# A change to a kernel

A Trainium2 kernel in raw Bass. Each change is traced through the code before it is run; then its result is given, and at the end why.

## The inputs

From the reference program:

~~~python
kernel_name = 'mk_gnn_resnorm_d4_gnn_r16_52c12a'
~~~

The reference program's inputs, by name, type and shape:

~~~text
x: float32 [6250, 32]
src: int32 [200000]
dst: int32 [200000]
edge_attr_16: float32 [200000, 16]
edge_attr_2: float32 [200000, 2]
edge_attr_32: float32 [200000, 32]
L0_gnn_eps: float32 [1]
L1_gnn_beta: float32 [1]
L2_gnn_weight: float32 [25, 32, 32]
L2_gnn_root_weight: float32 [32, 32]
L2_gnn_bias: float32 [32]
L3_gnn_edge_W: float32 [5, 16, 8]
L3_gnn_edge_b: float32 [5, 8]
L3_gnn_pre_W: float32 [5, 4, 24, 8]
L3_gnn_pre_b: float32 [5, 4, 8]
L3_gnn_post_W: float32 [5, 4, 32, 8]
L3_gnn_post_b: float32 [5, 4, 8]
L3_gnn_lin_W: float32 [5, 32, 32]
L3_gnn_lin_b: float32 [5, 32]
~~~

## The kernel

This version passes the check below. Parts that the changes do not touch are left out, as marked.

~~~python
from contextlib import ExitStack
import concourse.bass as bass
from concourse import mybir
F32 = mybir.dt.float32
I32 = mybir.dt.int32
BF16 = mybir.dt.bfloat16
F16 = mybir.dt.float16
ALU = mybir.AluOpType
ACT = mybir.ActivationFunctionType
AXX = mybir.AxisListType.X
NN = 6250
NC = 49
NP = 128 * NC
E = 200000
J = 1568
NE = 128 * J
C = 56
NCH = J // C
H = 14
NG = J // H
GR = 7
# ... lines 22 to 29 stand in the diff
C1 = 28
N1 = J // C1
class Chain:
    def __init__(self, sem):
        self.sem, self.n = sem, 0
    def up(self, instruction):
        self.n += 1
        return self.n
class Named:
    def __init__(self, make, tag, names, ended=()):
        self.sems, self.base = {}, {}
        free = list(ended)
        for n in names.split():
            self.sems[n], self.base[n] = free.pop(0) if free else (make(f"{tag}_{n}"), 0)
    def __getitem__(self, name):
        return self.sems[name]
    def at(self, name, value):
        return self.sems[name], self.base[name] + value
    def over(self, **ended):
        return [(self.sems[n], self.base[n] + v) for n, v in ended.items()]
def program(nc, x, src, dst, ea16, ea2, ea32, eps, beta, w2, root2, bias2,
            eW, eb, pW, pb, poW, pob, lW, lb, out):
    ctx = ExitStack()
    with ctx:
        ctx.enter_context(nc.allow_non_contiguous_dma(reason="small weights, flags and index rows"))
        def sem(name):
            return ctx.enter_context(nc.semaphore(name))
        def dram(name, shape, dt=F32):
            return nc.dram_tensor(name, shape, dt, kind="Internal").ap()
        def sb(st, name, shape, dt=F32):
            return st.enter_context(nc.sbuf_tensor(name, shape, dt))
# ... lines 61 to 77 left out
        ps = [ctx.enter_context(nc.psum_tensor(f"ps{i}", [128, 512], F32)) for i in range(4)]
        psv = ctx.enter_context(nc.psum_tensor("psv", [128, 2048], F32))
        ps += [psv[:, 512 * i:512 * i + 512] for i in range(4)]
# ... lines 81 to 83 left out
        iot = sb(ctx, "iot", [128, 128], BF16)
# ... lines 85 to 92 left out
        X = sb(ctx, "X", [128, NC, 32])
# ... lines 94 to 111 left out
        hpb = sb(ctx, "hpb", [128, J], BF16)
        ramp = sb(ctx, "ramp", [128, PG])
        bigs = sb(ctx, "bigs", [128, 2])
# ... lines 115 to 185 left out
        class Fix:
            def __init__(self, st_, tag):
# ... lines 188 to 192 left out
                self.row = sb(st_, tag + "row", [128, 64])
                self.row2 = sb(st_, tag + "row2", [128, 64])
        with ExitStack() as ph:
            E0 = [sb(ph, f"l0e{i}", [128, C, 32]) for i in range(2)]
            O0 = [sb(ph, f"l0o{i}", [128, C, 32]) for i in range(2)]
            F0 = Fix(ph, "f0")
        l0.close()
        with ExitStack() as ph:
# ... lines 201 to 208 left out
            ev = sb(ph, "l1e", [128, C1])
# ... lines 210 to 262 left out
        with ExitStack() as ph:
            XC = sb(ph, "xc", [128, NC, 32])
            QN = sb(ph, "qn", [128, PG * PH, 32])
            PN = RX
            G3 = [sb(ph, f"l3g{i}", [128, C, 32]) for i in range(2)]
# ... lines 268 to 274 stand in the diff
            XT = [OF[i][0:32, :, :].rearrange("p a b -> p (a b)")[:, 0:896].rearrange("p (a b) -> p a b", b=128)
                  for i in range(2)]
            QR = [O3[1][:, 0:50, :].rearrange("p a b -> p (a b)")[:, 1600 * i:1600 * i + 1600].rearrange(
                "p (a b) -> p a b", b=32) for i in range(2)]
# ... lines 279 to 285 stand in the diff
        s_dst, s_src, s_x = sem("dst_loaded"), sem("src_loaded"), sem("x_loaded")
        s_a32, s_a16, s_a2 = sem("a32_loaded"), sem("a16_loaded"), sem("a2_loaded")
        s_pads, s_zeroed = sem("pad_rows_stored"), sem("starts_zeroed")
        od = Named(sem, "order", "vec keys sum")
        met, met_sort = sem("all_met"), sem("all_met_in_sort")
        RANK = ("split oh used cnted base first p_oh at m1 hist cs csr lk red lb0 lb1 rows_t rows_c rows_w0 rows_w1")
        ra, rb, rd = Named(sem, "sorted", RANK), Named(sem, "bysrc", RANK), Named(sem, "bydst", "oh used cnted base first")
        def ranked(r):
            return r.over(split=1, oh=NG, used=NG, cnted=2, base=1, first=1, p_oh=NG, at=NG, m1=NG, hist=J + 1, cs=J,
                          csr=J, lk=NG, red=2 * NG, lb0=8 * NG, lb1=8 * NG, rows_t=13, rows_c=13, rows_w0=112,
                          rows_w1=96)
        sk = Named(sem, "sortkeys", "keys vec")
        so = Named(sem, "reorder", "pl0 pl1 packed ql0 ql1 unpacked qs0 qs1", ranked(ra))
        ss = Named(sem, "scattered", "sc0 sc1")
        sg = Named(sem, "seg", "vec keys pe pt out")
        sh = Named(sem, "segsrc", "vec keys pe pt out", sg.over(vec=2, keys=32, pe=1, pt=2, out=1))
        s_srcs, s_xin = sem("srcs_here"), sem("x_here")
        vec = sem("vector_chain")
        f_ = Named(sem, "fix", "row lastT carry carryT new back")
        ngs = [sem(f"node_rows_{g}") for g in range(NGR)]
        s_np = sem("node_places")
        ln = Named(sem, "norm", "var root")
        z0 = Named(sem, "l0", "g0 g1 e0 e1 added relu scan o0 o1")
        z1 = Named(sem, "l1", "sq root tab hat tabd hatd g0 g1 g2 k0 starts s0 s1 fill score ev em prod scan o0 o1 "
                              "cells celld sent0 sent1 row lastT fa fea fb feb carry carryT ma mea fixed")
        w3 = Named(sem, "w3", "zero loaded mm made", rd.over(oh=NG, used=NG, cnted=2, base=1))
# ... lines 312 to 318 stand in the diff
                   + z1.over(root=2, tab=2, hat=1, tabd=16, hatd=16, s0=16 * 28, s1=16 * 28, fill=N1, score=2 * N1,
                             ev=N1, em=N1, prod=N1, scan=N1, o0=16 * 28, o1=16 * 28, cells=16, celld=512,
                             lastT=2, fa=1, fea=1, fb=1, feb=1, carry=2, carryT=2))
        def meet(e, k):
            e.sem_inc(met, 1)
# ... lines 324 to 341 left out
        def consts_v(e, vc):
# ... lines 343 to 345 left out
            vc.up(e.tensor_copy(iot[:, :], ioti[:, :]).then_inc(vec, 1))
# ... lines 347 to 357 left out
        def inputs_sp(e):
# ... lines 359 to 365 left out
            e.dma_start(bcol[:, 0:1], eps.rearrange("(a b) -> a b", a=1).to_broadcast([128, 1])).then_inc(s_x, 16)
            e.dma_start(bcol[:, 1:2], beta.rearrange("(a b) -> a b", a=1).to_broadcast([128, 1])).then_inc(s_x, 16)
# ... lines 368 to 388 left out
        def order_v(e):
            e.memset(o_pl[:, :], -1).then_inc(od["vec"], 1)
            e.wait_ge(od["keys"], 32)
            e.tensor_copy(o_kf[:, :], o_ki[:, :]).then_inc(od["vec"], 1)
            e.tensor_copy(o_pf[:, :], o_pl[:, :]).then_inc(od["vec"], 1)
            e.wait_ge(od["vec"], 3)
            e.tensor_tensor(o_vi[:, 1:J], o_kf[:, 1:J], o_kf[:, 0:J - 1], ALU.is_lt).then_inc(od["vec"], 1)
            e.tensor_tensor(o_vi[:, 0:1], o_kf[:, 0:1], o_pf[:, :], ALU.is_lt).then_inc(od["vec"], 1)
            e.wait_ge(od["vec"], 5)
            e.tensor_reduce(o_vs[:, 0:1], o_vi[:, :], AXX, ALU.add).then_inc(od["vec"], 1)
            e.memset(o_vs[:, 1:2], 1.0).then_inc(od["vec"], 1)
            e.wait_ge(od["sum"], 1)
            e.tensor_scalar(flag[:, :], ps[0][0:1, 0:1], 1.0, None, ALU.min).then_inc(od["vec"], 1)
# ... lines 402 to 426 left out
        def rows_s(e, r, ktb):
            for i in range(13):
# ... lines 429 to 432 left out
                e.copy(ktb[i % 2][0:w, :], ps[i % 2][0:w, 0:128]).then_inc(r["rows_c"], 1)
# ... lines 434 to 438 left out
        def one_hots_v(e, b, g, lob, hib, signal):
            s = g % 2
            e.tensor_tensor(b.AH[s][:, :, :], iot[:, None, 0:NC].to_broadcast([128, H, NC]),
                            hib[:, g * H:(g + 1) * H, None].to_broadcast([128, H, NC]), ALU.is_equal)
            e.tensor_tensor(b.AL[s][:, :, :], iot[:, None, :].to_broadcast([128, H, 128]),
                            lob[:, g * H:(g + 1) * H, None].to_broadcast([128, H, 128]),
                            ALU.is_equal).then_inc(signal, 1)
        def histogram_v(e, vc, r, b, lob, hib, cnt_t, first_t, bank, bank2):
            for g in range(NG):
                if g >= 2:
                    e.wait_ge(r["used"], g - 1)
                one_hots_v(e, b, g, lob, hib, r["oh"])
# ... lines 451 to 464 left out
        def histogram_t(e, r, b, bank, bank2):
            for g in range(NG):
                s = g % 2
                e.wait_ge(r["oh"], g + 1)
# ... lines 469 to 477 left out
        def places_v(e, vc, r, b, lob, hib, pos, lbanks):
            def sums(g):
                s = g % 2
                e.wait_ge(r["lk"], g + 1)
                for k in range(2):
# ... lines 483 to 486 left out
                    with nc.allow_low_precision(reason="integers under 2**24"):
                        e.tensor_reduce(pos[:, g * H + 7 * k:g * H + 7 * k + 7], b.pr[:, :, :], AXX,
                                        ALU.add).then_inc(r["red"], 1)
                    e.wait_ge(r["red"], 2 * g + k + 1)
            for g in range(NG):
# ... lines 492 to 494 left out
                e.tensor_scalar(b.AT[s][:, :, :], b.LB[s][:, :, :], iotp[:, 0:1], None,
                                ALU.is_equal).then_inc(r["at"], 1)
                if g:
                    e.wait_ge(r["m1"], g)
                a = vc.up(e.tensor_tensor(b.EQ[:, :, :], b.LB[s][:, :, :],
                                          lob[:, g * H:(g + 1) * H, None].to_broadcast([128, H, 128]),
                                          ALU.is_equal).then_inc(vc.sem, 1))
                e.wait_ge(vc.sem, a)
                e.tensor_tensor(b.M1[s][:, :, :], b.EQ[:, :, :], trib[:, None, :].to_broadcast([128, H, 128]),
# ... lines 504 to 508 left out
        def places_t(e, r, b, first_t, bank, lbanks):
# ... lines 510 to 512 left out
            for g in range(NG):
                s = g % 2
                e.wait_ge(r["p_oh"], g + 1)
                for j in range(H):
# ... lines 517 to 524 left out
                    if g >= 2:
                        e.wait_ge(r["red"], 2 * (g - 2) + j // 7 + 1)
# ... lines 527 to 534 left out
        def places_s(e, r, b, bank):
            for g in range(NG):
                for j in range(H):
# ... lines 538 to 541 left out
                    e.copy(b.Cs[i % 2][:, :], ps[bank][:, 0:NC]).then_inc(r["cs"], 1)
                yield
        def places_sp(e, r, b):
            for g in range(NG):
# ... lines 546 to 551 left out
                e.dma_start(b.LB[s][:, :, :], KT[g * H:(g + 1) * H, :].rearrange("(o j) p -> o j p", o=1)
                            .to_broadcast([128, H, 128])).then_inc(r[f"lb{s}"], 16)
# ... lines 554 to 873 left out
        def layer0_v(e, vc, src_steps, dst_steps):
            for c in range(NCH):
                s, j0 = c % 2, c * C
# ... lines 877 to 904 left out
        def layer1_g(e):
            e.wait_ge(z1["tabd"], 16)
            for c in range(N1):
                s3, j0 = c % 3, c * C1
# ... lines 909 to 940 left out
        def layer1_sp(e, src_steps):
# ... lines 942 to 945 left out
            for c in range(N1):
                s, j0 = c % 2, c * C1
# ... lines 948 to 995 left out
        def cells_v(e, vc, k):
            j0 = 98 * k
# ... lines 998 to 1023 left out
        def layer1_v(e, vc, src_steps):
# ... lines 1025 to 1040 left out
            for c in range(N1):
                s, s3, j0, n = c % 2, c % 3, c * C1, C1
# ... lines 1043 to 1082 left out
                if c:
                    e.wait_ge(z1["scan"], c)
# ... lines 1085 to 1087 left out
                i.then_inc(z1["scan"], 1)
                e.wait_ge(z1["scan"], c + 1)
# ... lines 1090 to 1094 left out
            b = vc.up(e.tensor_scalar(fe[:, 1, :], wT[0:33, :], -1.0, BIG, ALU.add, ALU.mult).then_inc(vec, 1))
            b = vc.up(e.memset(fe[:, 2, :], -BIG).then_inc(vec, 1))
# ... lines 1097 to 1116 left out
            b = vc.up(e.tensor_scalar(fs[:, 4:5], pe[:, 0:1], -1.0, BIG, ALU.add, ALU.mult).then_inc(vec, 1))
# ... lines 1118 to 1122 left out
            e.wait_ge(z1["row"], 16)
# ... lines 1124 to 1150 left out
        def weights3_s(e):
            e.wait_ge(*w3.at("zero", 2))
            for l in range(5):
# ... lines 1154 to 1164 left out
                e.dma_start(PB[:, l, :], pb[l].rearrange("(o t) f -> o (t f)", o=1)
                            .to_broadcast([128, 32])).then_inc(w3["loaded"], 16)
                e.dma_start(LW[:, l, :], lW[l]).then_inc(w3["loaded"], 16)
                e.dma_start(LB_[:, l, :], lb[l].rearrange("(o f) -> o f", o=1)
                            .to_broadcast([128, 32])).then_inc(w3["loaded"], 16)
                e.dma_start(POB[:, l:l + 1], pob[l].rearrange("t (f o) -> (t f) o", o=1)).then_inc(w3["loaded"], 16)
        def weights3_t(e):
            e.wait_ge(*w3.at("loaded", 16 * N3))
            for l in range(5):
                if l:
                    e.wait_ge(*w3.at("made", 4 * l))
                e.matmul(ps[0][:, 0:32], EWT[:, l, :], PC[:, l, :], start=True, stop=True).then_inc(w3["mm"], 1)
                e.matmul(ps[1][:, 0:32], EB[:, l:l + 1].to_broadcast([8, 128]), PC[:, l, :],
                         start=True, stop=True).then_inc(w3["mm"], 1)
                e.matmul(ps[2][:, 0:32], BO[:, l, :, :].rearrange("a b c -> a (b c)"), LW[:, l, :],
                         start=True, stop=True).then_inc(w3["mm"], 1)
                e.matmul(ps[3][:, 0:32], POB[:, l:l + 1].to_broadcast([32, 128]), LW[:, l, :],
                         start=True, stop=True).then_inc(w3["mm"], 1)
        def weights3_v(e, vc):
# ... lines 1184 to 1188 left out
            for l in range(5):
                e.wait_ge(*w3.at("mm", 4 * l + 1))
                e.tensor_tensor(WR[:, l, :, :], ps[0][:, None, 0:32].to_broadcast([128, 8, 32]),
                                bm[:, :, None].to_broadcast([128, 8, 32]), ALU.mult).then_inc(w3["made"], 1)
                e.wait_ge(*w3.at("mm", 4 * l + 2))
                e.tensor_tensor(C0[:, l, :], ps[1][:, 0:32], PB[:, l, :], ALU.add).then_inc(w3["made"], 1)
                e.wait_ge(*w3.at("mm", 4 * l + 3))
                e.tensor_copy(AO[:, l, :], ps[2][:, 0:32]).then_inc(w3["made"], 1)
                e.wait_ge(*w3.at("mm", 4 * l + 4))
# ... lines 1198 to 1204 left out
        def pick_keys_v(e, vc):
# ... lines 1206 to 1210 left out
            a = vc.up(e.tensor_scalar(q_g[:, :], q_hib[:, :], float(PH), None, ALU.is_ge).then_inc(vec, 1))
# ... lines 1212 to 1218 left out
            vc.up(e.scalar_tensor_tensor(out=hpb[:, :], in0=q_g[:, :], scalar=-float(PH), in1=q_hib[:, :],
                                         op0=ALU.mult, op1=ALU.add).then_inc(vec, 1))
            for g in range(PG):
# ... lines 1222 to 1235 left out
        def turn_t(e):
            for c in range(NCH):
                e.wait_ge(kg[f"e{c % 2}"], 16 * (c // 2 + 1))
                for k in range(7):
                    if c and k in (0, 4):
                        e.wait_ge(kg["c"], 2 * c - 1 + k // 4)
                    x_ = e.transpose(ps[k // 4][:, 128 * (k % 4):128 * (k % 4) + 128],
                                     q_e[c % 2][:, 128 * k:128 * k + 128], ident[:, :])
                    if k in (3, 6):
                        x_.then_inc(kg["t"], 1)
        def turn_s(e):
            for c in range(NCH):
                for h in range(2):
# ... lines 1249 to 1252 left out
                    e.copy(q_et[c % 2][:, 4 * h:4 * h + w, :], ps[h][:, 0:128 * w].rearrange(
                        "p (a b) -> p a b", b=128)).then_inc(kg["c"], 1)
        def layer2_sp(e):
# ... lines 1256 to 1261 left out
            e.dma_start(bb[:, :], bias2.rearrange("(o f) -> o f", o=1).to_broadcast([128, 32])).then_inc(z2["w"], 16)
# ... lines 1263 to 1267 left out
        def layer2_t(e):
# ... lines 1269 to 1273 left out
            for c in range(NC):
                e.wait_ge(*z2.at("xtv", c + 1))
                for k in range(4):
                    if c:
                        e.wait_ge(*z2.at("evv" if k % 2 else "evs", 2 * (c - 1) + k // 2 + 1))
                    e.matmul(ps[2 + k][:, 0:512], XT2[:, c * 128:(c + 1) * 128],
                             w2s[:, 4 * k:4 * k + 4, :, :].rearrange("i a b o -> i (a b o)"),
                             start=True, stop=True).then_inc(z2["mm"], 1)
# ... lines 1282 to 1287 left out
        def layer2_s(e):
            for c in range(NC):
                for k in (0, 2):
                    e.wait_ge(*z2.at("mm", 4 * c + k + 1))
                    if c >= 2:
                        e.wait_ge(*z2.at(f"y{c % 2}", 16 * (c // 2)))
                    e.copy(Yb[c % 2][:, 512 * k:512 * k + 512], ps[2 + k][:, 0:512]).then_inc(z2["evs"], 1)
        def layer2_v(e, vc):
# ... lines 1296 to 1299 left out
            for c in range(NC):
                for k in (1, 3):
                    e.wait_ge(*z2.at("mm", 4 * c + k + 1))
# ... lines 1303 to 1305 left out
                if c % 16 == 15 or c == NC - 1:
                    n = c % 16 + 1
                    e.wait_ge(*z2.at("rmm", c // 16 + 1))
                    e.tensor_tensor(RX[:, c - n + 1:c + 1, :], ps[6][:, 0:32 * n].rearrange("p (a b) -> p a b", b=32),
                                    bb[:, None, :].to_broadcast([128, n, 32]), ALU.add).then_inc(z2["rx"], 1)
        def edges2_sp(e):
# ... lines 1312 to 1315 left out
            for c in range(N1):
                s = c % 2
                e.wait_ge(*z2.at("scan", c + 1))
                e.dma_start(slots(W2, c * C1, C1), O2[s][:, :, :]).then_inc(z2[f"o{s}"], 16)
        def edges2_g(e):
# ... lines 1321 to 1323 left out
            for c in range(N1):
                s3, j0 = c % 3, c * C1
                if c >= 3:
                    e.wait_ge(*z2.at("prod", c - 2))
                for j in range(C1):
                    e.indirect_dma_start(G2[s3][:, j, :, :].rearrange("p a b -> p (a b)"), None, Y,
                                         bass.IndirectOffsetOnAxis(ap=t4[:, j0 + j, 1:2], axis=0)).then_inc(
                        z2[f"g{s3}"], 16)
            e.wait_ge(*z2.at("o0", 16 * (N1 // 2)))
            e.wait_ge(*z2.at("o1", 16 * (N1 // 2)))
# ... lines 1334 to 1338 left out
        def edges2_t(e):
            segments_t(e, sh, pes)
            e.wait_ge(*z2.at("scan", N1))
# ... lines 1342 to 1346 left out
        def edges2_v(e, vc):
# ... lines 1348 to 1356 left out
            for c in range(N1):
                s, s3, j0, n = c % 2, c % 3, c * C1, C1
                fr = t4[:, j0:j0 + n, 2:4].bitcast(F32)
# ... lines 1360 to 1367 left out
                e.tensor_tensor(P2[:, :, :, :], G2[s3][:, :, :, :], wt[:, :, :, None].to_broadcast([128, n, 4, 32]),
# ... lines 1369 to 1377 left out
                if c:
                    e.wait_ge(*z2.at("scan", c))
                for f in range(32):
                    i = e.tensor_tensor_scan(O2[s][:, :, f], ks[:, j0:j0 + n], P2[:, :, 0, f],
                                             O2[1 - s][:, C1 - 1, f:f + 1] if c else 0.0, ALU.mult, ALU.add)
                i.then_inc(z2["scan"], 1)
            e.wait_ge(*z2.at("scan", N1))
# ... lines 1385 to 1389 left out
            for g in range(NGR):
                c0, c1 = GR * g, GR * g + GR
                e.wait_ge(ngs[g], 16 * GR * 3)
                a = vc.up(e.tensor_tensor(nd[:, c0:c1, :], nd[:, c0:c1, :],
                                          stb[:, 0, c0:c1, None].to_broadcast([128, GR, 32]),
# ... lines 1395 to 1401 left out
            e.wait_ge(z1["sq"], 3 * NGR)
        def layer3_g(e):
            for l in range(5):
                e.wait_ge(*z3.at("tq", 16 * NGR * (l + 1)))
                for c in range(NCH):
# ... lines 1407 to 1413 stand in the diff
                e.wait_ge(*z3.at("o0", 16 * (l + 1) * NCH // 2))
                e.wait_ge(*z3.at("o1", 16 * (l + 1) * NCH // 2))
                fix_g_row(e, F3, W3, 64, feq, 2 + l)
                fix_g_back(e, F3, W3, 64, feq, 2 + l)
                node_gather_g(e, O3[0][:, 0:NC, :], W3, lastq)
        def layer3_sp(e):
            def products(l, g):
                e.wait_ge(*z3.at("qn", NGR * l + g + 1))
                e.dma_start(node_view(TQ)[:, GR * g:GR * g + GR, :], QN[:, GR * g:GR * g + GR, :]).then_inc(z3["tq"], 16)
            def keys(m):
                j = C * (m // NB3 % NCH) + C - KP + SB * (m % NB3)
                if m >= 2:
                    e.wait_ge(*z3.at("oh", m - 1))
                e.dma_start(KB[m % 2][:, :], KG[j:j + SB, :].rearrange("(o j) p -> o (j p)", o=1).to_broadcast(
                    [128, 128 * SB])).then_inc(z3[f"kb{m % 2}"], 16)
            def load(i):
                if i >= 2:
                    e.wait_ge(*z3.at("mm", 4 * (i - 1)))
# ... lines 1432 to 1434 left out
            def store(i):
                e.wait_ge(*z3.at("lay", 2 * i + 2))
                e.dma_start(slots(W3, i % NCH * C, C), O3[i % 2][:, :, :]).then_inc(z3[f"o{i % 2}"], 16)
# ... lines 1438 to 1442 left out
            for l in range(5):
                for c in range(NCH):
                    i = l * NCH + c
                    if i + 1 < ALL3:
                        load(i + 1)
                    for b in range(NB3):
                        if NB3 * i + b + 2 < NB3 * ALL3:
                            keys(NB3 * i + b + 2)
                        if c and b == 0:
                            store(i - 1)
                store(l * NCH + NCH - 1)
                for g in range(NGR):
                    if l < 4:
                        products(l + 1, g)
                    else:
                        c0, c1 = GR * g, GR * g + GR
                        e.wait_ge(z1["sq"], 3 * NGR + g + 1)
# ... lines 1460 to 1468 left out
        def layer3_t(e):
            def products(l, g):
                c0, s, k = GR * g, g % 2, NGR * l + g
                e.wait_ge(*z3.at("xc", k + 1))
                if k:
                    e.wait_ge(*z3.at("qn", k))
# ... lines 1475 to 1478 left out
                    if c == 3:
                        i.then_inc(z3["xt"], 1)
                i.then_inc(z3["xt"], 1)
                for c in range(GR):
                    if c in (0, 4):
# ... lines 1484 to 1500 stand in the diff
                    e.wait_ge(*z3.at(f"e{i % 2}", 16 * (i // 2 + 1)))
                if m:
                    e.wait_ge(*z3.at("eev", m))
                for k in range(2 * d, min(2 * d + 2, 7)):
                    x_ = e.matmul(ps[3][:, 256 * (k % 2):256 * (k % 2) + 256], ET[i % 2][:, k, :],
                                  WR[:, l, :, :].rearrange("p a b -> p (a b)"), start=True, stop=True)
                x_.then_inc(z3["mm"], 1)
            for g in range(NGR):
                products(0, g)
            for l in range(5):
                e.wait_ge(*z3.at("xts", 2 * NGR * (l + 1)))
                e.wait_ge(*z3.at("qn", NGR * (l + 1)))
# ... lines 1513 to 1532 stand in the diff
                    if q:
                        e.wait_ge(*z3.at("zts", 2 * q))
                    for c in range(GR):
                        k = c // 4
                        m = e.transpose(ps[k][:, (c % 4) * 128:(c % 4) * 128 + 128], Z[s][:, c, :], ident[:, :])
                        if c == 3:
                            m.then_inc(z3["zt"], 1)
                    m.then_inc(z3["zt"], 1)
                    if q:
                        e.wait_ge(*z3.at("masks", q))
                    for c in range(GR):
                        if c in (0, 4):
                            e.wait_ge(*z3.at("zts", 2 * q + (1 if c == 0 else 2)))
# ... lines 1546 to 1549 left out
        def layer3_s(e):
            def products(l, g):
                s, k = g % 2, NGR * l + g
                e.wait_ge(*z3.at("xt", 2 * k + 1))
                if k >= 2:
                    e.wait_ge(*z3.at("pq", k - 1))
# ... lines 1556 to 1597 stand in the diff
                    if q >= 2:
                        e.wait_ge(*z3.at("nmm", q - 1))
                    e.copy(ZT[s][:, 0:4, :], ps[0][:, 0:512].rearrange("p (a b) -> p a b", a=4)).then_inc(z3["zts"], 1)
                    e.wait_ge(*z3.at("zt", 2 * q + 2))
                    e.copy(ZT[s][:, 4:7, :], ps[1][:, 0:384].rearrange("p (a b) -> p a b", a=3)).then_inc(z3["zts"], 1)
# ... lines 1603 to 1606 left out
        def layer3_v(e, vc):
            Zb = O3[0][:, 0:NC, :]
            def products(l, g):
# ... lines 1610 to 1613 left out
                if l:
                    e.wait_ge(*z3.at("tq", 16 * NGR * l))
                e.tensor_tensor(QN[:, c0:c0 + GR, :], pv[:, :, 32:64], C0[:, l, None, :].to_broadcast([128, GR, 32]),
                                ALU.add).then_inc(z3["qn"], 1)
            def parts(l):
                def by_group(t_):
                    return t_[:, :, :].rearrange("p (g h) f -> p g f h", g=PG)
                e.wait_ge(*z3.at("qn", NGR * (l + 1)))
                if l:
                    e.wait_ge(*z3.at("pk", KP * l * NCH))
                a = vc.up(e.tensor_copy(QS[:, :, :, 0, :], by_group(QN)).then_inc(vec, 1))
                e.wait_ge(vec, a)
                a = vc.up(e.tensor_tensor(by_group(QR[0]), by_group(QN), QS[:, :, :, 0, :],
                                          ALU.subtract).then_inc(vec, 1))
                e.wait_ge(vec, a)
                a = vc.up(e.tensor_copy(QS[:, :, :, 1, :], by_group(QR[0])).then_inc(vec, 1))
                e.wait_ge(vec, a)
                a = vc.up(e.tensor_tensor(by_group(QR[1]), by_group(QR[0]), QS[:, :, :, 1, :],
# ... lines 1632 to 1676 stand in the diff
            vc.up(e.memset(bigs[:, 1:2], -BIG).then_inc(vec, 1))
            e.wait_ge(vec, vc.n)
            e.sem_inc(z3["mr"], 1)
# ... lines 1680 to 1713 stand in the diff
                    w, zs = [128, GR, 32], Z[s]
                    if q >= 2:
                        e.wait_ge(*z3.at("zt", 2 * (q - 1)))
                    vc.up(e.tensor_copy(zs[:, :, 0:32], XC[:, c0:c1, :]).then_inc(vec, 1))
                    a = vc.up(e.tensor_tensor(nd[:, c0:c1, :], PN[:, c0:c1, :], cnt[:, c0:c1, None].to_broadcast(w),
# ... lines 1719 to 1725 left out
                    b = vc.up(e.tensor_tensor(zs[:, :, 96:128], nd2[:, c0:c1, :], has[:, c0:c1, None].to_broadcast(w),
                                              ALU.mult).then_inc(vec, 1))
                    e.wait_ge(vec, b)
                    e.tensor_tensor(zs[:, :, 32:64], zs[:, :, 64:96], rc[:, c0:c1, None].to_broadcast(w),
                                    ALU.mult).then_inc(z3["z"], 1)
                    e.wait_ge(*z3.at("nmm", q + 1))
                    e.tensor_tensor(nd[:, c0:c1, :], ps[2][:, 0:32 * GR].rearrange("p (a b) -> p a b", b=32),
                                    CO[:, l, None, :].to_broadcast(w), ALU.add).then_inc(z3["masks"], 1)
                    e.wait_ge(*z3.at("masks", q + 1))
# ... lines 1735 to 1837 left out
        def tensor(e):
# ... lines 1839 to 1860 left out
            e.wait_ge(*z2.at("mm", 4 * NC))
# ... lines 1862 to 1908 left out
~~~

## The check

Each version is built for the chip and then run in the instruction-level simulator with its race detector on. The run must end, and the outputs must be finite and agree with the reference within bounds. A version can fail by a data race, a semaphore race, a deadlock, NaN or inf, wrong values, a read of memory that it has not written, or a refusal by the build. The simulator fills memory that was never written with NaN and refuses most reads of bytes that still belong to an earlier tile.

## Change 1, to the kernel above

~~~diff
--- before.py
+++ after.py
@@ -22,8 +22,8 @@
 NGR = NC // GR
 PG = 10
 PH = 5
-KP = 18
-SB = 6
+KP = 20
+SB = 5
 NB3 = KP // SB
 ALL3 = 5 * NCH
 BIG = 3.0e38
@@ -268,7 +268,7 @@
             ET = [sb(ph, f"l3t{i}", [128, 7, 128]) for i in range(2)]
             V3 = psv[:, 0:32 * (C + 1)].rearrange("p (f j) -> p f j", j=C + 1)
             OF = [sb(ph, f"l3of{i}", [128, 32, C + 1]) for i in range(2)]
-            MR = [sb(ph, f"l3mr{i}", [128, 32, C + 1], BF16) for i in range(2)]
+            MR = [sb(ph, f"l3mr{i}", [128, 32, C + 1]) for i in range(2)]
             O3 = [sb(ph, f"l3o{i}", [128, C, 64]) for i in range(2)]
             Z, ZT = ([t_[:, :, :].rearrange("p a b -> p (a b)")[:, 896 * i:896 * i + 896].rearrange(
                 "p (a b) -> p a b", b=128) for i in range(2)] for t_ in G3)
@@ -279,7 +279,8 @@
             QS = sb(ph, "qs", [128, PG, 32, 3, PH], BF16)
             KB = [sb(ph, f"kb{i}", [128, SB * 128], F16) for i in range(2)]
             OH = [sb(ph, f"oh{i}", [128, PG, SB * 128], BF16) for i in range(2)]
-            M5 = sb(ph, "m5", [128, KP, PH])
+            M5 = [sb(ph, f"m5{i}", [128, KP, PH]) for i in range(2)]
+            PA = [sb(ph, f"pa{i}", [128, 32 * 3, PH]) for i in range(2)]
             PT = [sb(ph, f"pt{i}", [128, 32 * 3, PH]) for i in range(2)]
             F3 = Fix(ph, "f3")
         s_const = sem("const_made")
@@ -312,7 +313,7 @@
         z2 = Named(sem, "l2", "g0 g1 g2 w xt xtv mm evs evv y0 y1 rmm rx t4 prod scan o0 o1",
                    z1.over(g0=16 * C1 * 19, g1=16 * C1 * 19, g2=16 * C1 * 18) + ranked(rb))
         kg = Named(sem, "pickkeys", "split rows_t rows_c rows_w0 rows_w1 e0 e1 t c w0 w1")
-        z3 = Named(sem, "l3", "g0 g1 e0 e1 oh ev red add scan lay o0 o1 kb0 kb1 tq out qn parts pk mm eev mr z zt zts "
+        z3 = Named(sem, "l3", "g0 g1 e0 e1 oh ev eva red m5 add scan lay o0 o1 kb0 kb1 tq out qn parts pk mm eev mr z zt zts "
                               "nmm masks xc xt xts pq",
                    z0.over(g0=16 * C * 14, g1=16 * C * 14, e0=16 * 14, e1=16 * 14, added=NCH, relu=NCH, scan=NCH,
                            o0=16 * 14, o1=16 * 14)
@@ -1407,7 +1408,7 @@
                     i = l * NCH + c
                     s = i % 2
                     if i >= 2:
-                        e.wait_ge(*z3.at("add", i - 1))
+                        e.wait_ge(*z3.at("add", 4 * (i - 1)))
                     for j in range(C - KP):
                         e.indirect_dma_start(G3[s][:, j, :], None, TQ, bass.IndirectOffsetOnAxis(
                             ap=srcs[:, c * C + j:c * C + j + 1], axis=0)).then_inc(z3[f"g{s}"], 16)
@@ -1484,17 +1485,16 @@
                         e.wait_ge(*z3.at("xts", 2 * k + (1 if c == 0 else 2)))
                     i = e.matmul(ps[5][:, 64 * c:64 * c + 64], XT[s][:, c, :], BPQ[:, l, :], start=True, stop=True)
                 i.then_inc(z3["pq"], 1)
-            def pick(m, tiles):
-                e.wait_ge(*z3.at("oh", m + 1))
-                for c in tiles:
-                    r = SB * m + c
-                    if r >= 3:
-                        e.wait_ge(*z3.at("ev", r - 2))
-                    for g in range(PG):
-                        x_ = e.matmul(ps[r % 3][:, 0:480], OH[m % 2][:, g, 128 * c:128 * c + 128],
-                                      QS[:, g, :, :, :].rearrange("p f s h -> p (f s h)"), start=g == 0,
-                                      stop=g == PG - 1)
-                    x_.then_inc(z3["pk"], 1)
+            def pick(r):
+                m, c = r // SB, r % SB
+                if c == 0:
+                    e.wait_ge(*z3.at("oh", m + 1))
+                if r >= 3:
+                    e.wait_ge(*(z3.at("eva", (r - 3) // 4 + 1) if r % 4 == 2 else z3.at("ev", r - 2 - (r - 2) // 4)))
+                for g in range(PG):
+                    x_ = e.matmul(ps[r % 3][:, 0:480], OH[m % 2][:, g, 128 * c:128 * c + 128],
+                                  QS[:, g, :, :, :].rearrange("p f s h -> p (f s h)"), start=g == 0, stop=g == PG - 1)
+                x_.then_inc(z3["pk"], 1)
             def mix(l, i, d):
                 m = 4 * i + d
                 if d == 0:
@@ -1513,20 +1513,17 @@
                 for c in range(NCH):
                     i = l * NCH + c
                     if c == 0:
-                        mix(l, i, 0)
                         e.wait_ge(*z3.at("parts", l + 1))
-                    pick(NB3 * i, range(SB))
-                    pick(NB3 * i + 1, range(SB))
-                    if c:
-                        mix(l, i, 0)
-                    for d in range(3):
-                        pick(NB3 * i + 2, (2 * d, 2 * d + 1))
-                        mix(l, i, d + 1)
+                    for k in range(KP):
+                        pick(KP * i + k)
+                        if k in (10, 15, 17, 19):
+                            mix(l, i, (10, 15, 17, 19).index(k))
                 i = (l + 1) * NCH
                 e.wait_ge(*z3.at("lay", 2 * i))
                 e.wait_ge(*z3.at("eev", 4 * i))
                 fix_t(e, F3, O3[(i - 1) % 2][:, C - 1, :], 64, 2 + l)
-                e.wait_ge(*z3.at("ev", KP * i))
+                e.wait_ge(*z3.at("ev", KP * i * 3 // 4))
+                e.wait_ge(*z3.at("eva", KP * i // 4))
                 for g in range(NGR):
                     s, q = g % 2, NGR * l + g
                     e.wait_ge(*z3.at("z", q + 1))
@@ -1556,42 +1553,58 @@
                 e.copy(XT[s][:, 0:4, :], ps[3][0:32, 0:512].rearrange("p (a b) -> p a b", a=4)).then_inc(z3["xts"], 1)
                 e.wait_ge(*z3.at("xt", 2 * k + 2))
                 e.copy(XT[s][:, 4:7, :], ps[4][0:32, 0:384].rearrange("p (a b) -> p a b", a=3)).then_inc(z3["xts"], 1)
-            def masks(i):
+            def masks(i, step):
                 row = m01[:, None, i % NCH * C:(i % NCH + 1) * C].to_broadcast([128, 32, C])
                 if i:
-                    e.wait_ge(*z3.at("scan", 2 * i - 1))
-                e.copy(MR[0][:, :, 1:C + 1], row).then_inc(z3["mr"], 1)
-                if i:
-                    e.wait_ge(*z3.at("scan", 2 * i))
-                e.activation(MR[1][:, :, 1:C + 1], row, ACT.Identity, bias=bigs[:, 1:2], scale=BIG).then_inc(z3["mr"], 1)
-            def lay(i):
-                for step in range(2):
-                    e.wait_ge(*z3.at("scan", 2 * i + step + 1))
-                    if i >= 2 and step == 0:
-                        e.wait_ge(*z3.at(f"o{i % 2}", 16 * (i // 2)))
-                    e.copy(O3[i % 2][:, :, 32 * step:32 * step + 32],
-                           OF[step][:, :, 1:C + 1].rearrange("p f j -> p j f")).then_inc(z3["lay"], 1)
+                    e.wait_ge(*z3.at("scan", 4 * (i - 1) + 2 * step + 2))
+                if step:
+                    e.activation(MR[1][:, :, 1:C + 1], row, ACT.Identity, bias=bigs[:, 1:2],
+                                 scale=BIG).then_inc(z3["mr"], 1)
+                else:
+                    e.copy(MR[0][:, :, 1:C + 1], row).then_inc(z3["mr"], 1)
+            def lay(i, step):
+                e.wait_ge(*z3.at("scan", 4 * i + 2 * step + 2))
+                if i >= 2 and step == 0:
+                    e.wait_ge(*z3.at(f"o{i % 2}", 16 * (i // 2)))
+                e.copy(O3[i % 2][:, :, 32 * step:32 * step + 32],
+                       OF[step][:, :, 1:C + 1].rearrange("p f j -> p j f")).then_inc(z3["lay"], 1)
+            def by_h(r):
+                c, n = r % KP, r // 4
+                e.wait_ge(*z3.at("pk", r + 1))
+                if n >= 2:
+                    e.wait_ge(*z3.at("red", r - 7))
+                e.wait_ge(*z3.at("m5", r // KP + 1))
+                for h in range(PH):
+                    x_ = e.activation(PA[n % 2][:, :, h], ps[r % 3][:, 0:480].rearrange("p (a h) -> p a h", h=PH)[:, :, h],
+                                      ACT.Copy, scale=M5[r // KP % 2][:, c, h:h + 1])
+                x_.then_inc(z3["eva"], 1)
             for g in range(NGR):
                 products(0, g)
             e.wait_ge(*z3.at("mr", 1))
-            masks(0)
+            masks(0, 0)
+            masks(0, 1)
             for l in range(5):
                 for c in range(NCH):
                     i = l * NCH + c
-                    if c:
-                        lay(i - 1)
-                        masks(i)
-                    for d in range(4):
-                        w = 16 if d < 3 else 8
-                        e.wait_ge(*z3.at("mm", 4 * i + d + 1))
-                        if i:
-                            e.wait_ge(*z3.at("scan", 2 * i))
-                        e.copy(V3[:, :, 16 * d + 1:16 * d + w + 1].rearrange("p f j -> p j f"),
-                               ps[3][:, 0:32 * w].rearrange("p (a b) -> p a b", b=32)).then_inc(z3["eev"], 1)
+                    for k in range(KP):
+                        if k % 4 == 3:
+                            by_h(KP * i + k)
+                        if c and k in (8, 13):
+                            lay(i - 1, k // 13)
+                            masks(i, k // 13)
+                        if k >= 15 and k % 2 or k == 14:
+                            d = 0 if k == 14 else (k - 13) // 2
+                            e.wait_ge(*z3.at("mm", 4 * i + d + 1))
+                            if i:
+                                e.wait_ge(*z3.at("scan", 4 * i))
+                            w = 16 if d < 3 else 8
+                            e.copy(V3[:, :, 16 * d + 1:16 * d + w + 1].rearrange("p f j -> p j f"),
+                                   ps[3][:, 0:32 * w].rearrange("p (a b) -> p a b", b=32)).then_inc(z3["eev"], 1)
                 i = (l + 1) * NCH - 1
-                lay(i)
-                if l < 4:
-                    masks(i + 1)
+                for step in range(2):
+                    lay(i, step)
+                    if l < 4:
+                        masks(i + 1, step)
                 for g in range(NGR):
                     s, q = g % 2, NGR * l + g
                     e.wait_ge(*z3.at("zt", 2 * q + 1))
@@ -1632,45 +1645,68 @@
                                           ALU.subtract).then_inc(vec, 1))
                 e.wait_ge(vec, a)
                 e.tensor_copy(QS[:, :, :, 2, :], by_group(QR[1])).then_inc(z3["parts"], 1)
-            def one_hots(m):
+            def one_hots(m, groups):
                 if m == NB3 * ALL3:
                     return
-                e.wait_ge(*z3.at(f"kb{m % 2}", 16 * (m // 2 + 1)))
-                if m >= 2:
-                    e.wait_ge(*z3.at("pk", SB * (m - 1)))
-                for g in range(PG):
+                if groups[0] == 0:
+                    e.wait_ge(*z3.at(f"kb{m % 2}", 16 * (m // 2 + 1)))
+                    if m >= 2:
+                        e.wait_ge(*z3.at("pk", SB * (m - 1)))
+                for g in groups:
                     x_ = e.tensor_scalar(OH[m % 2][:, g, :], KB[m % 2][:, :], ramp[:, g:g + 1], None, ALU.is_equal)
-                x_.then_inc(z3["oh"], 1)
-            def evict(m):
-                i, q = m // NB3, SB * (m % NB3)
-                for c in range(q, q + SB + 1):
-                    r = KP * i + c
-                    if c < q + SB:
-                        e.wait_ge(*z3.at("pk", r + 1))
-                        if r >= 2:
-                            e.wait_ge(*z3.at("red", r - 1))
-                        e.tensor_tensor(PT[r % 2][:, :, :], ps[r % 3][:, 0:480].rearrange("p (a h) -> p a h", h=PH),
-                                        M5[:, c, None, :].to_broadcast([128, 96, PH]), ALU.mult).then_inc(z3["ev"], 1)
-                    if c > q:
-                        e.wait_ge(*z3.at("ev", r))
-                        e.tensor_reduce(G3[i % 2][:, C - KP + c - 1, :], PT[(r - 1) % 2][:, :, :].rearrange(
-                            "p (f s) h -> p f (s h)", s=3), AXX, ALU.add).then_inc(z3["red"], 1)
-            def scan(i, step):
+                if groups[-1] == PG - 1:
+                    x_.then_inc(z3["oh"], 1)
+            def by_h(r):
+                e.wait_ge(*z3.at("pk", r + 1))
+                n = r - r // 4
+                if n >= 2:
+                    e.wait_ge(*z3.at("red", r - 1 - (r % 4 < 2)))
+                e.tensor_tensor(PT[n % 2][:, :, :], ps[r % 3][:, 0:480].rearrange("p (a h) -> p a h", h=PH),
+                                M5[r // KP % 2][:, r % KP, None, :].to_broadcast([128, 96, PH]),
+                                ALU.mult).then_inc(z3["ev"], 1)
+            def together(r):
+                if r % 4 == 3:
+                    e.wait_ge(*z3.at("eva", r // 4 + 1))
+                    p = PA[r // 4 % 2]
+                else:
+                    e.wait_ge(*z3.at("ev", r + 1 - r // 4))
+                    p = PT[(r - r // 4) % 2]
+                e.tensor_reduce(G3[r // KP % 2][:, C - KP + r % KP, :], p[:, :, :].rearrange(
+                    "p (f s) h -> p f (s h)", s=3), AXX, ALU.add).then_inc(z3["red"], 1)
+            def add(i, d):
+                w = 16 if d < 3 else 8
+                if d == 0:
+                    e.wait_ge(*z3.at("red", KP * (i + 1)))
+                    e.wait_ge(*z3.at(f"g{i % 2}", 16 * (C - KP) * (i // 2 + 1)))
+                e.wait_ge(*z3.at("eev", 4 * i + d + 1))
+                v = V3[:, :, 16 * d + 1:16 * d + w + 1]
+                e.tensor_tensor(v, v, G3[i % 2][:, 16 * d:16 * d + w, :].rearrange("p j f -> p f j"),
+                                ALU.add).then_inc(z3["add"], 1)
+            def scan(i, step, half):
                 op0, op1 = ((ALU.mult, ALU.add), (ALU.add, ALU.max))[step]
-                if i + step:
-                    e.wait_ge(*z3.at("scan", 2 * i + step))
+                f0, k = 16 * half, 4 * i + 2 * step + half
+                if k:
+                    e.wait_ge(*z3.at("scan", k))
                 if i % NCH:
-                    a = vc.up(e.tensor_copy(V3[:, :, 0], OF[step][:, :, C]).then_inc(vec, 1))
+                    a = vc.up(e.tensor_copy(V3[:, f0:f0 + 16, 0], OF[step][:, f0:f0 + 16, C]).then_inc(vec, 1))
                 else:
-                    a = vc.up(e.memset(V3[:, :, 0], -BIG if step else 0.0).then_inc(vec, 1))
-                e.wait_ge(vec, a)
-                e.wait_ge(*z3.at("add", i + 1))
+                    a = vc.up(e.memset(V3[:, f0:f0 + 16, 0], -BIG if step else 0.0).then_inc(vec, 1))
+                e.wait_ge(vec, a)
+                e.wait_ge(*z3.at("add", 4 * i + 4))
                 e.wait_ge(*z3.at("mr", 2 * i + step + 2))
                 if i:
                     e.wait_ge(*z3.at("lay", 2 * i + step - 1))
-                e.tensor_tensor_scan(OF[step][:, :, :].rearrange("p f j -> p (f j)"),
-                                     MR[step][:, :, :].rearrange("p f j -> p (f j)"),
-                                     psv[:, 0:32 * (C + 1)], 0.0, op0, op1).then_inc(z3["scan"], 1)
+                x0, x1 = (C + 1) * f0, (C + 1) * (f0 + 16)
+                e.tensor_tensor_scan(OF[step][:, :, :].rearrange("p f j -> p (f j)")[:, x0:x1],
+                                     MR[step][:, :, :].rearrange("p f j -> p (f j)")[:, x0:x1],
+                                     psv[:, x0:x1], 0.0, op0, op1).then_inc(z3["scan"], 1)
+            def which(i):
+                j0 = i % NCH * C + C - KP
+                if i >= 2:
+                    e.wait_ge(*z3.at("eva", KP // 4 * (i - 1)))
+                    e.wait_ge(*z3.at("ev", KP * 3 // 4 * (i - 1)))
+                e.tensor_tensor(M5[i % 2][:, :, :], hpb[:, j0:j0 + KP, None].to_broadcast([128, KP, PH]),
+                                iot[:, None, 0:PH].to_broadcast([128, KP, PH]), ALU.is_equal).then_inc(z3["m5"], 1)
             a = vc.up(e.memset(MR[0][:, :, 0], 0.0).then_inc(vec, 1))
             b = vc.up(e.memset(MR[1][:, :, 0], -BIG).then_inc(vec, 1))
             vc.up(e.memset(QN[:, NC:PG * PH, :], 0.0).then_inc(vec, 1))
@@ -1680,34 +1716,38 @@
             for g in range(NGR):
                 c0 = GR * g
                 e.tensor_copy(XC[:, c0:c0 + GR, :], X[:, c0:c0 + GR, :]).then_inc(z3["xc"], 1)
-            one_hots(0)
+            one_hots(0, range(PG))
+            which(0)
             for g in range(NGR):
                 products(0, g)
             for l in range(5):
                 parts(l)
                 for c in range(NCH):
                     i = l * NCH + c
-                    j0 = c * C + C - KP
-                    a = vc.up(e.tensor_tensor(M5[:, :, :], hpb[:, j0:j0 + KP, None].to_broadcast([128, KP, PH]),
-                                              iot[:, None, 0:PH].to_broadcast([128, KP, PH]),
-                                              ALU.is_equal).then_inc(vec, 1))
-                    e.wait_ge(vec, a)
-                    for b in range(NB3):
-                        one_hots(NB3 * i + b + 1)
-                        if c and b < 2:
-                            scan(i - 1, b)
-                        evict(NB3 * i + b)
-                    if c:
-                        e.wait_ge(*z3.at("scan", 2 * i))
-                    e.wait_ge(*z3.at("red", KP * (i + 1)))
-                    e.wait_ge(*z3.at("eev", 4 * i + 4))
-                    e.wait_ge(*z3.at(f"g{i % 2}", 16 * (C - KP) * (i // 2 + 1)))
-                    e.tensor_tensor(V3[:, :, 1:C + 1], V3[:, :, 1:C + 1], G3[i % 2][:, :, :].rearrange("p j f -> p f j"),
-                                    ALU.add).then_inc(z3["add"], 1)
+                    for k in range(KP):
+                        r = KP * i + k
+                        if k == 0:
+                            e.wait_ge(*z3.at("m5", i + 1))
+                        if k % 4 != 3:
+                            by_h(r)
+                        if k:
+                            together(r - 1)
+                        if k % SB < 4:
+                            one_hots(r // SB + 1, ((0, 1, 2), (3, 4, 5), (6, 7), (8, 9))[k % SB])
+                        if c and 2 <= k < 6:
+                            add(i - 1, k - 2)
+                        if c and k in (7, 8, 11, 12):
+                            scan(i - 1, k // 11, int(k in (8, 12)))
+                        if k == 16 and i + 1 < ALL3:
+                            which(i + 1)
+                    together(KP * i + KP - 1)
                 i = (l + 1) * NCH - 1
-                scan(i, 0)
-                scan(i, 1)
-                e.wait_ge(*z3.at("scan", 2 * i + 2))
+                for d in range(4):
+                    add(i, d)
+                for step in range(2):
+                    scan(i, step, 0)
+                    scan(i, step, 1)
+                e.wait_ge(*z3.at("scan", 4 * i + 4))
                 fix_v(e, vc, F3, 64, [(0, 32, False), (32, 64, True)], contT, wT, 2 + l)
                 for g in range(NGR):
                     c0, c1, s, q = GR * g, GR * g + GR, g % 2, NGR * l + g
~~~

### Trace

1. The diff, hunk by hunk.
 - KP 18→20, SB 6→5, so NB3 goes 3→4.
 - MR becomes F32. M5 becomes two buffers, and PA (two buffers) is new. KB and OH shrink with SB.
 - z3 gains the names `eva` and `m5`.
 - layer3_g: the `add` wait is scaled by 4.
 - layer3_t: `pick` works per column r into `ps[r % 3]`, and mix moves to k = 10, 15, 17, 19.
 - layer3_s: masks and lay are split by step. A new `by_h` on ScalarE reads `ps[r % 3]` into PA. The V3 copies move to k = 14, 15, 17, 19.
 - layer3_v: one_hots runs in groups, by_h and together replace evict, `add` is in four parts, scan is in halves, and `which` fills M5.
 - layer3_sp is not altered, but its loops use NB3, SB and KP.

2. Semaphore reuse. The new z3 list has 33 names (g0 to e1 4, oh to m5 5, add scan lay 3, o0 to kb1 4, tq out 2, qn to mm 4, eev to zt 4, zts nmm masks 3, xc to pq 4). The freed ones are 9 from z0 and 24 from z1, so 33. `xts` and `pq` land on z1's `carry` and `carryT`, with base 2 each. The lines that count those are left out. Nothing printed contradicts them.

3. Space per partition. MR adds 7296 bytes, KB gives back 512, OH gives back 5120, M5 adds 440 and PA adds 3840, which is +5944. The total cannot be formed from what is printed.

4. New operands. ScalarE by_h reads PSUM and writes SBUF with a [128,1] scale, which the ScalarE page allows. `add` has one PSUM tensor input (v) and one SBUF input (G3), within the one-PSUM-input rule. GpSimd touches no PSUM.

5. Eviction order. Columns with r%4 == 3 go to ScalarE, the rest to VectorE. For r=20: r%4 = 0, so the wait is `ev` ≥ 18-4 = 14. Column 17 is not a ScalarE column, and it is VectorE number 17-4+1 = 14, so this agrees. For r=22: `eva` ≥ 19//4+1 = 5, which is column 19. PT reuse at r=4: n=3, and `red` ≥ 4-1-1 = 2 covers column 1, the column with n=1. PA reuse at r=11: n=2, and `red` ≥ 4 covers column 3. These counts hold.

6. M5. which(0) precedes the loop, and which(i+1) runs at k=16. For i+1=2, `eva` ≥ 5 and `ev` ≥ 15 mean that every column of i=0 is done, so buffer 0 is free. Closed.

7. Scan halves. Half 0 covers psv 0:912 and half 1 covers 912:1824. Each restarts at its own column 0, because MR column 0 is 0 or -BIG. Copies of the next V3 wait for `scan` ≥ 4i, and masks and lay wait for 4(i-1)+2·step+2. For i=1, lay(0,0) wants 2 and lay(0,1) wants 4. The counts agree.

8. V3 banks. `add` part 0 waits only for `eev` ≥ 4i+1, yet ScalarE's copy of part 3 is issued after by_h of column 19. Could ScalarE write V3 while VectorE adds in the same banks? V3 strides through all four psv banks in both accesses, and the PSUM page says that same-bank access by two engines collides even at different bytes. `red` ≥ 20 implies by_h(19) through `eva`, but not the following copy. Nothing printed orders part 3's copy before add part 0. Whether the two overlap depends on timing, so this stays a possible fault.

9. The queue of SP against the new schedule. The printed loop is `for b in range(NB3):` with `keys(NB3 * i + b + 2)` and then `if c and b == 0: store(i - 1)`. At i=1 (c=1) SP issues keys(6), then store(0), then keys(7), keys(8), keys(9). store(0) waits for `lay` ≥ 2·0+2 = 2.

10. Who raises `lay` to 2? Only lay(0,1) on ScalarE, at i=1, k=13 (`c and k in (8, 13)`, step 13//13 = 1). It waits for `scan` ≥ 0+2+2 = 4. The fourth scan is scan(0,1,1) on VectorE at i=1, k=12 (`k in (7, 8, 11, 12)`, with half 1 at 8 and 12).

11. What VectorE meets before k=12 of i=1. At k=0, one_hots(20//5+1 = 5) wants keys(5), issued at i=0, b=3. At k=5, one_hots(6) wants keys(6), issued before store(0). At k=7 and 8, scan step 0 runs and `scan` = 2, so ScalarE does lay(0,0) and `lay` = 1. At k=10, r=30 and 30//5+1 = 7, and 10%5 = 0 gives groups (0,1,2). With `groups[0] == 0`, VectorE waits for `kb1` ≥ 16·(7//2+1) = 64.

12. Could `kb1` already be at 64? Odd keys so far are 1, 3 and 5, which make 48. The fourth is keys(7), which SP issues at b=1, after store(0). Lines 1438 to 1442 are left out, but the loop's indices start at m=2, so only keys 0 and 1 remain to precede it. An earlier keys(7) would in any case wait for `oh` ≥ 6, meaning one_hots(5).

13. The cycle closes. VectorE at k=10 waits for keys(7). SP holds keys(7) behind store(0), which waits for lay(0,1). ScalarE's lay(0,1) waits for scan(0,1,1). That scan sits at k=12 on VectorE, behind k=10. An engine's wait blocks its own later instructions, so no schedule escapes. With NB3=3, the one-hots between the two scans wanted keys(3i+2), which came before the store. The fourth block of keys is what crosses it.

14. Weighing. The bank overlap in step 8 is possible, and depends on whether ScalarE's short copy lags. The cycle in step 13 is certain at the second chunk of the first layer-3 pass, before any layer-3 output. The forecast is that the kernel stops with VectorE, SP and ScalarE waiting on one another.

Verdict before the run: it deadlocks (chance of passing: 3 in 100).

### Result

The version failed with a data race.

~~~text
PsumBankConflict: PSUM bank conflict (core 0): DVE READ(psv) and the earlier Activation WRITE(psv) both use PSUM bank 4, partitions 0-31, and nothing orders them: the earlier instruction is Activation instruction #2212 and engine DVE is only synchronized with Activation instructions through #2211.
Prior Instruction I-14327 : ACT TensorCopy wait:S[l1_scan]>=60 out=[dt.float32@psv_set+49:[[2048, 128], [1, 8], [57, 32]]] in=[dt.float32@ps3_set:[[512, 128], [1, 256]]]  update:S[l1_o0]++1
Current Instruction I-39226 : DVE TensorTensor wait:S[l1_o0]>=449 out=[dt.float32@psv_set+1:[[2048, 128], [57, 32], [1, 16]]] in=[dt.float32@psv_set+1:[[2048, 128], [57, 32], [1, 16]], dt.float32@l3g0_set:[[1792, 128], [1, 32], [32, 16]]] op=AluOpType.add  update:S[l1_root]++1
~~~

## Trying a fix

Step 8 found this: the DVE add waits `eev` ≥ 1 (base 448, hence 449), while Activation's part-3 write at psv+49 shares bank 4; part 0 needs all four copies. The deadlock of steps 9 to 13 is still hidden, so `store` also moves behind keys(4i+3).

~~~diff
--- before.py
+++ after.py
@@ -1450,5 +1450,5 @@
                         if NB3 * i + b + 2 < NB3 * ALL3:
                             keys(NB3 * i + b + 2)
-                        if c and b == 0:
+                        if c and b == 1:
                             store(i - 1)
                 store(l * NCH + NCH - 1)
@@ -1679,5 +1679,5 @@
                     e.wait_ge(*z3.at("red", KP * (i + 1)))
                     e.wait_ge(*z3.at(f"g{i % 2}", 16 * (C - KP) * (i // 2 + 1)))
-                e.wait_ge(*z3.at("eev", 4 * i + d + 1))
+                e.wait_ge(*z3.at("eev", 4 * i + 4))
                 v = V3[:, :, 16 * d + 1:16 * d + w + 1]
                 e.tensor_tensor(v, v, G3[i % 2][:, 16 * d:16 * d + w, :].rearrange("p j f -> p f j"),
~~~

All four copies precede add part 0, and the next chunk's copies already wait for `scan` ≥ 4i. ScalarE's part 3 needs nothing from VectorE's k=2, so no new cycle arises. With keys(4i+3) before the store, VectorE reaches k=12, and keys(4i+4) is wanted only at k=15. The recounted waits hold; left-out lines and the semaphores newly taken for `xts` and `pq` remain a risk. Chance of passing: 83 in 100.

The patched version passed the check.

The run confirms both lines together; neither was tested alone, and the patched version was not run on a chip. The `eev` count cures the race by ordering all four copies before the adds. Only part 3's copy is newly ordered before the adds: the message shows DVE already synchronized through the Activation instruction just before it, as `red` at `KP * (i + 1)` implies by way of `by_h` of column 19. The adds stay split. The store hunk gives up issuing the store before keys(4i+3). That the cycle would have stopped the kernel rests on the code, not on a run. No other printed place needs the same mending.

## Why change 1 failed

The rule that decides the race comes from the message and the PSUM page: two engines in one bank and quadrant must be ordered, disjoint columns included. The earlier kernel waited for `eev` at `4 * i + 4` before its single add.

The second fault has its own rule: a queue must not hold a load behind a store whose data comes only after the consumer of that load. With three key blocks per chunk, the block wanted between the scans preceded the store.

Results on a chip could be wrong if the two accesses overlap: the page measures `PSUM_COLLISION`, wrong reads and dropped writes. Whether they overlap in time on a chip was not measured.

The trace in hindsight. Step 8 found this pair, then set it aside: "Whether the two overlap depends on timing, so this stays a possible fault." That assumed the checker judges by overlap. It judges by missing order, and step 8 had already found no printed order.

Step 14 then ranked a later event first. `if c and 2 <= k < 6` places `add(0, 0)` at k = 2 of chunk 1, while the cycle of steps 9 to 13 needs VectorE to reach k = 10. With missing order taken as a race, comparing those two indices would have given the right forecast.

The cycle itself recounts correctly, but no run showed it: the race ended the first run before it, and the patched version removes it with `if c and b == 1`, which issues keys(6) and keys(7) before `store(0)`. The counts of steps 2, 3 and 5 hold, among them 33 names and +5944 bytes.

To carry over. When one PSUM operation is split into parts with staggered waits, check the banks and quadrants that each part's accesses reach, not only its columns, and treat any unordered pair of accesses by two engines to the same bank and quadrant as a race. Rank it against a deadlock by which instruction is reached first.
